# A change to a kernel

A Trainium2 kernel in raw Bass. Each change is traced through the code before it is run; then its result is given, and at the end why.

## The inputs

The reference program's inputs, by name, type and shape:

~~~text
L0_attn_x: float32 [16, 512, 256]
L0_attn_w_q: float32 [16, 256]
L0_attn_b_q: float32 [16]
L0_attn_w_k: float32 [16, 256]
L0_attn_b_k: float32 [16]
L0_ffn_weight: float32 [256, 256]
L1_attn_qkv_w: float32 [256, 768]
L1_attn_c1: float32 []
L1_attn_c2: float32 []
L1_attn_conv1_w: float32 [4, 1, 3]
L1_attn_gn_g: float32 [4]
L1_attn_gn_b: float32 [4]
L1_attn_conv2_w: float32 [1, 4, 3]
L1_attn_conv2_b: float32 [1]
L1_attn_ch_w1: float32 [256, 64]
L1_attn_ch_b1: float32 [64]
L1_attn_ch_w2: float32 [64, 256]
L1_attn_ch_b2: float32 [256]
L1_attn_proj_w: float32 [256, 256]
L1_attn_proj_b: float32 [256]
L1_ffn_shared_w1: float32 [512, 256]
L1_ffn_shared_w2: float32 [256, 512]
L1_ffn_expert_w1: float32 [8, 512, 256]
L1_ffn_expert_w2: float32 [8, 256, 512]
L1_ffn_router_w: float32 [8, 256]
L1_ffn_ln_gamma: float32 [256]
L1_ffn_ln_beta: float32 [256]
~~~

## The kernel

This version passes the check below. Parts that the changes do not touch are left out, as marked.

~~~python
import numpy as np
import concourse.bass as bass
from concourse import mybir
from contextlib import ExitStack
F32 = mybir.dt.float32
F32R = mybir.dt.float32r
F16 = mybir.dt.float16
BF16 = mybir.dt.bfloat16
I32 = mybir.dt.int32
ALU = mybir.AluOpType
ACT = mybir.ActivationFunctionType
AX = mybir.AxisListType
P = 128
B, SEQ, D = 16, 512, 256
TOK = B * SEQ
NT = SEQ // P
# ... lines 17 to 38 left out
assert NEARLY <= -(-(BEARLY * SEQ - NE * (SLOT - 1)) // SLOT)
# ... lines 40 to 46 left out
NGR, NGB, NGS, NGY, NGI = 5, 4, 3, 4, 8
RNE = 12582912.0
NEG = -1e30
# ... lines 50 to 52 left out
OFF = [P * sum(NT - i for i in range(k)) for k in range(NT + 1)]
PER = {
    "proj": 1, "score": NT, "scoreT": NT, "pv": NT, "x1T": DC, "ffn": 2, "x2T": DC, "gate1": 1, "gate2": 1, "dqk": NT,
    "fuse": 1, "u": 2, "nmrow": 1, "hT": 2, "logits": 1, "up": FC, "down": 2,
    "qkhi": 1, "exp": NT, "T1h": DC, "TTh": DC, "nmr": 1, "x1c": NT, "sq2": NT, "x2s": NT, "sq3": NT, "gate_r": 1, "gexp": 1, "PS": 1, "Mh": 1,
    "U": 2, "hn": NT, "HT": 2, "rexp": 1, "silu": FC, "Sh": FC,
    "qklo": 1, "max": NT, "rinv": NT, "x1": NT, "T1l": DC, "x2": 2, "x2p": 1, "TTl": DC,
# ... lines 60 to 63 left out
def at(name, b, i=0):
    return PER[name] * b + i + 1
# ... lines 66 to 68 left out
def program(nc, t, ctx):
    pe, act, dve, pool, sp = nc.tensor, nc.scalar, nc.vector, nc.gpsimd, nc.sync
    here = [-(-nc.sbuf_base // 64) * 64]
    def sb(name, shape, dt=F32):
        size = 4 if dt in (F32, F32R, I32) else 2
        for d in shape[1:]:
            size *= d
        at_ = here[0]
        here[0] = -(-(at_ + size) // 32) * 32
        assert here[0] <= nc.sbuf_usable_end, (name, here[0])
        return nc.alloc_sbuf_tensor_at(name, list(shape), dt, offset=at_, align_bytes=32)
    def ring(name, n, shape, dt=F32):
        return [sb(f"{name}{i}", shape, dt) for i in range(n)]
    banks = [ctx.enter_context(nc.psum_tensor(f"bank{i}", [P, BANK], F32)) for i in range(8)]
    hrec = nc.dram_tensor("hrec", [ROWS, HREC], F32)
    rrec = nc.dram_tensor("rrec", [ROWS, RREC], F32)
    ident = sb("ident", [P, P])
    ident16 = sb("ident16", [P, P], F16)
# ... lines 87 to 93 stand in the diff
    from_prev = sb("from_prev", [P, P])
    from_next = sb("from_next", [P, P])
    edge_prev = sb("edge_prev", [P, P])
    edge_next = sb("edge_next", [P, P])
# ... lines 98 to 118 left out
    W0T = sb("W0T", [P, DC, D], F32R)
# ... lines 120 to 130 left out
    e2s = sb("e2s", [P, NE + 1, D])
# ... lines 132 to 214 left out
    HT = sb("HT", [P, 2, DC, SEQ], F16)
    HN = ring("HN", 2, [P, NT, HREC])
    S = ring("S", 2, [P, SEQ])
    Sh = sb("Sh", [P, FC, SEQ], F16)
    Sl = sb("Sl", [P, FC, SEQ], F16)
# ... lines 220 to 238 left out
    HTx = sb("HTx", [P, 2, DC, SEQ], F16)
# ... lines 240 to 243 left out
    XT = sb("XT", [P, DC, SEQ])
    Qs = sb("Qs", [P, SEQ], F32R)
    Ks = sb("Ks", [P, SEQ], F32R)
    PT = ring("PT", 2, [P, OFF[NT]])
    X = ring("X", 2, [P, NT, D + 1])
    X1 = sb("X1", [P, NT, D])
    T1h = sb("T1h", [P, DC, SEQ], F32R)
    T1l = sb("T1l", [P, DC, SEQ], F32R)
# ... lines 252 to 254 left out
    TTh = sb("TTh", [P, DC, SEQ], F16)
    TTl = sb("TTl", [P, DC, SEQ], F16)
# ... lines 257 to 263 left out
    G_T = ring("G_T", NGB, [P, 2, DC, SLOT], F16)
# ... lines 265 to 310 left out
    m_dd = sb("m_dd", [P, NRUN])
    m_ex = sb("m_ex", [P, NPAIR * NGT])
    m_e8 = sb("m_e8", [P, NPAIR * NGT])
    m_e16 = sb("m_e16", [P, NPAIR * NGT])
# ... lines 315 to 321 stand in the diff
    ).split() + list(PER)
    s = {n: ctx.enter_context(nc.semaphore(n)) for n in names}
    xv = t["x"].rearrange("(b j p) d -> b p j d", j=NT, p=P)
    xTv = t["xT"].rearrange("(c p) (b n) -> b p c n", p=P, n=SEQ)
# ... lines 326 to 368 left out
    def sp_program():
# ... lines 370 to 381 left out
        def load_e1(q):
# ... lines 383 to 385 left out
            if q == 1:
                sp.wait_ge(s["m0"], 5)
            elif q >= 2:
                sp.wait_ge(s["m1"], 5 * q)
            w = t["sw1"] if e == NE else t["ew1"][e]
            sp.dma_start(e1n[:], w.rearrange("(c p) n -> p c n", p=P)).then_inc(s["e0n"], 16)
        def load_e2(q):
# ... lines 393 to 395 left out
            if q >= 1:
                sp.wait_ge(s["m0"], 7 * q + 5)
            w = t["sw2"] if e == NE else t["ew2"][e]
            sp.dma_start((e2n if q else e2n0)[:], w.rearrange("(c p) n -> p c n", p=P)).then_inc(s["e1n"], 16)
        def turn_e1(q):
            if not 0 <= q < NMAP:
                return
            sp.wait_ge(s["m0"], 7 * q + 5)
            sp.dma_start_transpose(E1T[:, expert(q)].rearrange("p f c n -> p (f c) n"), ev1[:]).then_inc(s["et0"], 16)
        def turn_e2(q):
            if not 0 <= q < NMAP:
                return
            sp.wait_ge(s["m1"], 5 * q + 5)
            sp.dma_start_transpose(E2T[:, expert(q)].rearrange("p f (c n) -> p (f c) n", n=P),
                                   ev2[:].rearrange("p f c n -> p (f c n)")).then_inc(s["et1"], 16)
# ... lines 411 to 423 left out
        def pad_rows():
            sp.wait_ge(s["vset"], 1)
# ... lines 426 to 429 left out
        def maxima(b):
            if not NROW <= b < B:
                return
            with nc.allow_non_contiguous_dma(reason="a column of each tile into one row"):
                for j in range(NT):
                    sp.wait_ge(s["max"], at("max", b, j))
                    sp.dma_start(Qs[96:97, j * P:(j + 1) * P].bitcast(F32), NM[b % 2][:, j:j + 1].bitcast(F32)).then_inc(s["nmd"], 16)
# ... lines 437 to 483 left out
        def gload(w):
            if not 0 <= w < NG:
                return
            if w == 0:
# ... lines 488 to 491 left out
                sp.wait_ge(s["x2"], at("x2", B - 1, 1))
# ... lines 493 to 556 left out
    def pe_program():
# ... lines 558 to 566 left out
        def score(b, i):
            if not 0 <= b < B:
                return
            if i == 0:
                pe.wait_ge(s["qklo"], at("qklo", b))
# ... lines 572 to 575 left out
            bk, w = banks[(1, 0)[i % 2]], (i + 1) * P
            pe.matmul(bk[:, 0:w], Qs[:, i * P:(i + 1) * P], Ks[:, 0:w], start=True, stop=False)
            pe.matmul(bk[:, i * P:w], identb[:], maskb[:], start=False, stop=True).then_inc(s["score"], 1)
# ... lines 579 to 585 left out
        def scoreT(b, k):
            if not 0 <= b < B:
                return
            if b < NROW:
                pe.wait_ge(s["nmr"], at("nmr", b))
            else:
                pe.wait_ge(s["nmd"], 16 * NT * (b - NROW + 1))
# ... lines 593 to 606 stand in the diff
            for k in range(i + 1):
                o = OFF[k] + (i - k) * P
                last = pe.matmul(bk[:, 0:D + 1], PT[b % 2][:, o:o + P], X[b % 2][:, k, :], start=k == 0, stop=k == i)
            last.then_inc(s["pv"], 1)
        def x1T(b, c):
# ... lines 612 to 618 left out
            for j in range(NT):
                last = pe.transpose(banks[3][:, j * P:(j + 1) * P], X1[:, j, c * P:(c + 1) * P], ident[:])
            last.then_inc(s["x1T"], 1)
        def ffn(b, i):
            if not 0 <= b < B:
                return
            if b == 0 and i == 0:
                pe.wait_ge(s["W0T"], 1)
            if i == 0:
                pe.wait_ge(s["T1l"], at("T1l", b, 1))
            else:
                pe.wait_ge(s["x2"], at("x2", b, 0))
            for j in (2 * i, 2 * i + 1):
                out = banks[3][:, j % 2 * D:(j % 2 + 1) * D]
                for c in range(DC):
                    pe.matmul(out, T1h[:, c, j * P:(j + 1) * P], W0T[:, c, :], start=c == 0, stop=False)
                    last = pe.matmul(out, T1l[:, c, j * P:(j + 1) * P], W0T[:, c, :], start=False, stop=c == DC - 1)
            last.then_inc(s["ffn"], 1)
        def x2T(b, c):
# ... lines 638 to 642 left out
            for j in range(NT):
                last = pe.transpose(banks[3][:, j * P:(j + 1) * P], X2[b % NX2][:, j, c * P:(c + 1) * P], ident[:])
# ... lines 645 to 663 left out
        def dqk(b, j):
# ... lines 665 to 679 left out
            bk, o = banks[(5, 5, 4, 5)[j]], slice(j * P, (j + 1) * P)
            for c in range(DC):
                pe.matmul(bk[:], TTh[:, c, o], WCh[:, c, :], start=c == 0, stop=False)
                pe.matmul(bk[:], TTh[:, c, o], WCl[:, c, :], start=False, stop=False)
                last = pe.matmul(bk[:], TTl[:, c, o], WCh[:, c, :], start=False, stop=c == DC - 1)
# ... lines 685 to 710 left out
        def nb(g):
# ... lines 712 to 714 left out
            if g >= 1:
                pe.wait_ge(s["e2s"], g + 2)
            if g == B // GB - 1:
                pe.wait_ge(s["guard"], 20)
            pe.matmul(taps[0], from_prev[:], A_tok, start=True, stop=False)
            pe.matmul(taps[0][:, :, 1:NT], edge_prev[:], A_tok[:, :, 0:NT - 1], start=False, stop=True)
            pe.matmul(taps[1], ident[:], A_tok, start=True, stop=True)
# ... lines 722 to 735 left out
        def nb2(g):
# ... lines 737 to 741 left out
            pe.matmul(out2, ident[:], o_t[:, 1], start=False, stop=False)
# ... lines 743 to 751 left out
        def hT(b, k):
# ... lines 753 to 755 left out
            if b == 0:
                pe.wait_ge(s["guard"], 10)
# ... lines 758 to 763 left out
            for j in range(NT):
                last = pe.transpose(banks[6 + k][:, j * P:(j + 1) * P], HN[b % 2][:, j, k * P:(k + 1) * P], ident[:])
# ... lines 766 to 808 left out
        def rank(b):
# ... lines 810 to 816 left out
            if b == BEARLY:
                pe.matmul(total, onesb[:], ACC[b % 2][:], start=True, stop=True)
            if b == B - 1:
                pe.matmul(total, onesb[:], ACC[b % 2][:], start=True, stop=False)
                for j in range(NT):
                    pe.matmul(total, onesb[:], tile(j), start=False, stop=j == NT - 1)
            pe.matmul(o, onesb[0:1, :], ebase[0:1, None, :].to_broadcast([1, NT, NE]), start=True, stop=False)
            pe.matmul(o, before[:], OH[:, b * NT:(b + 1) * NT, :], start=False, stop=False)
            for j in range(NT - 1):
                pe.matmul(o[:, (j + 1) * NE:], onesb[:], tile(j)[:, None, :].to_broadcast([P, NT - 1 - j, NE]), start=False, stop=False)
            pe.matmul(o, onesb[:], ACC[b % 2][:, None, :].to_broadcast([P, NT, NE]), start=False, stop=True).then_inc(s["rank"], 1)
        def w0sum():
            pe.wait_ge(s["rest"], 1)
            pe.matmul(banks[2][:, 0:1], ones[:], wsum[:, 0:1], start=True, stop=True).then_inc(s["w0sum"], 1)
        def w0T():
            pe.wait_ge(s["rest"], 6)
            for c in range(DC):
                for o in range(DC):
                    last = pe.transpose(banks[2][:, c * D + o * P:c * D + (o + 1) * P], w0[:, o, c * P:(c + 1) * P], ident[:])
            last.then_inc(s["w0T"], 1)
        def w_row():
            pe.wait_ge(s["wsc"], 1)
            pe.transpose(banks[5][0:1, 0:P], w_max[:, 0:1], ident[:]).then_inc(s["wscT"], 1)
        def w_all():
            pe.wait_ge(s["wsc"], 2)
            pe.matmul(banks[5][:, 0:1], ones[0:1, :], w_max[0:1, 1:2], start=True, stop=True).then_inc(s["wscB"], 1)
        def m_sum():
            pe.wait_ge(s["wsc"], 12)
            for c in range(DC):
                last = pe.matmul(banks[5][:, 0:1], ones[:], m_abs[:, 2, c:c + 1], start=c == 0, stop=c == DC - 1)
            last.then_inc(s["mscB"], 1)
        def rest_gate():
            pe.wait_ge(s["tiny"], NTINY)
            pe.wait_ge(s["rest"], 9)
            pe.wait_ge(s["W0T"], 1)
# ... lines 852 to 854 left out
        def map_dg(q):
            if not 0 <= q < NMAP:
                return
            pe.wait_ge(s["m1"], 5 * q + 5)
            if q == 1:
                pe.wait_ge(s["e2s"], 1)
            elif q >= 2:
                pe.wait_ge(s["ode"], NO * (q - 1))
            for c in range(DC):
                last = pe.matmul(banks[6 if q < 2 else 2][:, c * P:(c + 1) * P], esc[:, 1, c:c + 1].to_broadcast([P, P]), ident[:], start=True, stop=True)
            last.then_inc(s["dgm"], 1)
# ... lines 866 to 868 left out
        def guard_max(w):
            pe.wait_ge(s["guard"], 10 * w + 1)
            pe.wait_ge(s["et1"], 16 * (NMAP if w else 1))
            if w:
                pe.wait_ge(s["e2s"], NMAP)
            pe.transpose(banks[2 if w else 7][0:1, 0:P], smax[:, NE + 1:NE + 2], ident[:]).then_inc(s["smaxT"], 1)
        def guard_bound(w):
            pe.wait_ge(s["guard"], 10 * w + 3)
            if w == 0:
                pe.wait_ge(s["e2s"], 2)
            pe.matmul(banks[2 if w else 6][:, 0:1], ones[0:1, :], tmp2[0:1, 4:5], start=True, stop=True).then_inc(s["sbound"], 1)
        def guard_bias(w):
            pe.wait_ge(s["guard"], 10 * w + 4)
            pe.wait_ge(s["et0"], 16 * (NMAP if w else 1))
# ... lines 883 to 891 left out
        pe.wait_ge(s["const"], NCONST)
        pe.wait_ge(s["vset"], 4)
        expert_of = {}
        def gTr(w):
# ... lines 896 to 902 left out
            for c in range(DC):
                for j in range(NGT):
                    o = c * SLOT + j * P
                    last = pe.transpose(tr_bank(w)[:, o:o + P], G_h[w % NGR][:, j, c * P:(c + 1) * P], ident[:])
            last.then_inc(s["gTr"], 1)
        def gup(w, i):
# ... lines 909 to 911 left out
            if f0 == 0:
                if w == 0:
                    pe.wait_ge(s["early"], NFIRST)
                    pe.wait_ge(s["guard"], 20)
# ... lines 916 to 933 left out
            bk, gt = up_bank(w, i), G_T[w % NGB]
            for ff in (f0, f0 + 1):
                o = (ff - f0) * SLOT
                for a, b, e in [(0, SLOT, expert_of[w, 0])] if w < NF else [(j * P, (j + 1) * P, expert_of[w, j]) for j in range(NGT)]:
                    for k, (x, c) in enumerate([(x, c) for x in range(2) for c in range(DC)]):
                        last = pe.matmul(bk[:, o + a:o + b], E1T[:, e, ff, c, :],
# ... lines 940 to 959 left out
        w0sum()
        w_all()
        score(0, 0)
        score(0, 1)
        score(0, 2)
        w0T()
        score(0, 3)
# ... lines 967 to 978 stand in the diff
        x1T(0, 0)
        score(1, 0)
        map_dg(0)
        score(1, 1)
# ... lines 983 to 988 left out
        scoreT(1, 0)
        scoreT(1, 1)
        scoreT(1, 2)
        scoreT(1, 3)
# ... lines 993 to 1014 left out
        scoreT(2, 0)
        map_dg(1)
        scoreT(2, 1)
        ffn(1, 1)
        scoreT(2, 2)
        scoreT(2, 3)
# ... lines 1021 to 1050 left out
        scoreT(3, 0)
        u(1, 0)
        gn2(0)
        scoreT(3, 1)
        scoreT(3, 2)
        u(1, 1)
        scoreT(3, 3)
# ... lines 1058 to 1082 left out
        scoreT(4, 0)
        scoreT(4, 1)
        logits(0)
        up(0, 0)
        scoreT(4, 2)
        ffn(3, 1)
        scoreT(4, 3)
# ... lines 1090 to 1130 left out
        scoreT(5, 0)
        u(3, 0)
        gn2(1)
        scoreT(5, 1)
        u(3, 1)
        scoreT(5, 2)
# ... lines 1137 to 1386 left out
    def act_program():
        def qk(b):
# ... lines 1389 to 1391 left out
            if b >= 1:
                act.wait_ge(s["scoreT"], at("scoreT", b - 1, 3))
            act.activation(Qs[0:64, :], banks[0][0:64, :], ACT.Identity, bias=bqk[0:64, :])
            act.activation(Ks[0:64, :], banks[0][64:128, :], ACT.Identity, bias=bqk[64:128, :])
            act.activation(Qs[64:128, :], banks[0][0:64, :], ACT.Identity, bias=bqk[0:64, :]).then_inc(s["qkhi"], 1)
        def exp(b, k):
            if not 0 <= b < B:
                return
            act.wait_ge(s["scoreT"], at("scoreT", b, k))
            if b >= 2:
                act.wait_ge(s["pv"], at("pv", b - 2, 3))
            act.activation(PT[b % 2][:, OFF[k]:OFF[k + 1]], banks[(1, 0)[k % 2]][:, 0:(NT - k) * P], ACT.Exp).then_inc(s["exp"], 1)
        def nmr_(b):
# ... lines 1405 to 1407 left out
            act.activation(Qs[96:97, :], banks[0][0:1, :], ACT.Copy).then_inc(s["nmr"], 1)
        def x1c(b, j):
# ... lines 1410 to 1412 left out
            act.activation(X1[:, j, :], X1[:, j, :], ACT.Identity, bias=mv[0][:, j, 0:1], scale=-1.0).then_inc(s["x1c"], 1)
        def sq2(b, j):
            if not 0 <= b < B:
                return
            act.wait_ge(s["x2"], at("x2", b, j // 2))
            if b * NT + j >= 2:
                act.wait_ge(s["sq2"], NT * b + j - 1)
            if b >= 2 and j == 0:
                act.wait_ge(s["ve1"], b - 1)
            act.activation(junk2[:, j % 2, :], X2[b % NX2][:, j, :], ACT.Square, scale=D ** -0.5 / T_UP,
                           accum_out=SQ2[b % 2][:, j:j + 1]).then_inc(s["sq2"], 1)
        def x2s(b, j):
# ... lines 1425 to 1430 left out
            act.activation(x, x, ACT.Copy, scale=R2[b % 2][:, j:j + 1]).then_inc(s["x2s"], 1)
# ... lines 1432 to 1457 left out
        def gate_r(b):
# ... lines 1459 to 1463 left out
            act.activation(R1[:], banks[4][0:RED, 0:1], ACT.Relu, bias=cb1[:], scale=1.0 / (SEQ * T_UP)).then_inc(s["gate_r"], 1)
        def gexp(b):
# ... lines 1466 to 1468 left out
            act.activation(CHW[:], CHW[:], ACT.Exp, scale=-1.0).then_inc(s["gexp"], 1)
        def PS_(b):
# ... lines 1471 to 1478 left out
            act.activation(PS[:, 1, :], pw[:, 1, :], ACT.Copy, scale=CHW[:, 1:2]).then_inc(s["PS"], 1)
# ... lines 1480 to 1493 left out
        def oexp(g):
# ... lines 1495 to 1497 left out
            act.activation(o_e[:], o_e[:], ACT.Exp, scale=-1.0).then_inc(s["oexp"], 1)
# ... lines 1499 to 1503 left out
        def hn(b, j):
            if not 0 <= b < B:
                return
            if j == 0:
# ... lines 1508 to 1511 left out
                if b < 2:
                    act.wait_ge(s["guard"], 10)
            act.activation(HN[b % 2][:, j, 0:D], X2[b % NX2][:, j, :], ACT.Copy, scale=R3[b % 4][:, 0, j:j + 1]).then_inc(s["hn"], 1)
        def HT_(b, k):
# ... lines 1516 to 1518 left out
            if b == B - 1:
                act.wait_ge(s["guard"], 20)
# ... lines 1521 to 1523 left out
            act.activation(ht(b)[:, 0, k, :], banks[6 + k][:], ACT.Copy, scale=gamc[:, k:k + 1]).then_inc(s["HT"], 1)
        def rexp(b):
# ... lines 1526 to 1528 left out
            act.activation(r_lg[:], r_lg[:], ACT.Exp, scale=hdn[:]).then_inc(s["rexp"], 1)
        def silu(b, f):
# ... lines 1531 to 1535 left out
            act.activation(S[f % 2][:], banks[(7, 6)[f % 2]][:], ACT.Silu, bias=e1b[:, NE, f:f + 1],
                           scale=e1s[:, NE, f:f + 1]).then_inc(s["silu"], 1)
        def Sh_(b, f):
# ... lines 1539 to 1543 left out
            act.activation(Sh[:, f, :], S[f % 2][:], ACT.Copy, scale=sdn[:, 0:1]).then_inc(s["Sh"], 1)
        def map_r0(q):
            if not 0 <= q < NMAP:
                return
            act.wait_ge(s["m0"], 7 * q + 3)
            for c in range(FC):
                last = act.activation(e1n[:, c, :], e1n[:, c, :], ACT.Identity, bias=rne[:, 0:1], scale=esr[:, 0, c:c + 1])
            last.then_inc(s["eround0"], 1)
        def map_r1(q):
            if not 0 <= q < NMAP:
                return
            act.wait_ge(s["m1"], 5 * q + 3)
            w = e2n if q else e2n0
            for c in range(DC):
                last = act.activation(w[:, c, :], w[:, c, :], ACT.Identity, bias=rne[:, 0:1], scale=esr[:, 1, c:c + 1])
            last.then_inc(s["eround1"], 1)
        def map_s(q):
            if not 0 <= q < NMAP:
                return
            act.wait_ge(s["dgm"], q + 1)
            act.activation(e2s[:, expert(q), :], banks[6 if q < 2 else 2][:, 0:D], ACT.Copy).then_inc(s["e2s"], 1)
        def one_r0(g):
            if g >= 0:
                map_r0(g + 2)
# ... lines 1568 to 1573 left out
        def W0T_():
            act.wait_ge(s["rest"], 8)
            for c in range(DC):
                last = act.activation(W0T[:, c, :], banks[2][:, c * D:(c + 1) * D], ACT.Identity, bias=tmp2[:, c:c + 1])
            last.then_inc(s["W0T"], 1)
# ... lines 1579 to 1583 left out
        act.wait_ge(s["vset"], 1)
        act.activation(warm[:], warm[:], ACT.Exp)
        act.wait_ge(s["vset"], 4)
        def gT(w):
# ... lines 1588 to 1592 left out
            for c in range(DC):
                last = act.activation(G_T[w % NGB][:, 0, c, :], tr_bank(w)[:, c * SLOT:(c + 1) * SLOT], ACT.Copy, scale=gamc[:, c:c + 1])
            last.then_inc(s["gT"], 1)
        expert_of = {}
        def gsilu(w, i):
# ... lines 1598 to 1600 left out
            if f0 == 0:
                if w == 0:
                    act.wait_ge(s["early"], NFIRST)
                    act.wait_ge(s["guard"], 20)
# ... lines 1605 to 1618 left out
            bk = up_bank(w, i)
            for ff in (f0, f0 + 1):
                o = (ff - f0) * SLOT
                for a, b, e in [(0, SLOT, expert_of[w, 0])] if w < NF else [(j * P, (j + 1) * P, expert_of[w, j]) for j in range(NGT)]:
                    last = act.activation(G_S[w % NGS][:, ff, a:b], bk[:, o + a:o + b], ACT.Silu, bias=e1b[:, e, ff], scale=e1s[:, e, ff])
                last.then_inc(s["gsilu"], 1)
        def gSh(w):
# ... lines 1626 to 1635 left out
            act.activation(G_Sh[w % NGB], G_S[w % NGS][:], ACT.Copy, scale=sdn[:, 1:2]).then_inc(s["gSh"], 1)
        def gn(w, j):
            if not 0 <= w < NG:
                return
            act.wait_ge(s["gnb"], at("gnb", w))
            yj = G_y[w % NGY][:, j, :]
            act.activation(yj, yj, ACT.Identity, bias=gnb4[w % 4][:, j:j + 1], scale=rstd[w % 4][:, j:j + 1]).then_inc(s["gn"], 1)
# ... lines 1643 to 1653 stand in the diff
        x1c(0, 2)
        qk(1)
        x1c(0, 3)
# ... lines 1657 to 1663 stand in the diff
        sq2(0, 2)
        sq2(0, 3)
        exp(1, 0)
        exp(1, 1)
        exp(1, 2)
        exp(1, 3)
        x2s(0, 0)
# ... lines 1671 to 1676 stand in the diff
        x1c(1, 1)
        x1c(1, 2)
        gate_r(0)
        map_r1(1)
# ... lines 1681 to 1688 left out
        exp(2, 0)
        sq2(1, 0)
        exp(2, 1)
        exp(2, 2)
        exp(2, 3)
# ... lines 1694 to 1718 left out
        map_r0(2)
# ... lines 1720 to 1722 left out
        exp(3, 0)
# ... lines 1724 to 1726 left out
        exp(3, 1)
        exp(3, 2)
        x2s(2, 3)
        exp(3, 3)
# ... lines 1731 to 1742 left out
        for g in range(0, 6):
# ... lines 1744 to 1759 left out
            exp(2 * g + 4, 0)
            exp(2 * g + 4, 1)
            sq3(2 * g + 1, 0)
            exp(2 * g + 4, 2)
            sq2(2 * g + 3, 0)
            sq2(2 * g + 3, 1)
            exp(2 * g + 4, 3)
# ... lines 1767 to 1805 left out
            map_r0(g + 3)
# ... lines 1807 to 1820 left out
            exp(2 * g + 5, 0)
            x2s(2 * g + 4, 3)
            exp(2 * g + 5, 1)
            exp(2 * g + 5, 2)
            exp(2 * g + 5, 3)
# ... lines 1826 to 2034 left out
    def dve_program():
        def mv_(b, j):
            if not 0 <= b < B:
                return
            dve.wait_ge(s["bn0"], NT * b + j + 1)
            if b >= 1:
                dve.wait_ge(s["ve0"], b)
                dve.wait_ge(s["x1c"], at("x1c", b - 1, j))
            dve.bn_aggr(mv[0][:, j, :], bst[0][:, j, :]).then_inc(s["mv0"], 1)
        def ve0(b):
            if not 0 <= b < B:
                return
            dve.wait_ge(s["mv0"], NT * (b + 1))
            if b >= 1:
                dve.wait_ge(s["ve1"], b)
            dve.tensor_scalar(rstd[0][:], mv[0][:, :, 1], LN_EPS / T_UP ** 2, LN_EPS * LN_EPS / T_UP ** 2, ALU.mult, ALU.add).then_inc(s["ve0"], 1)
        def ve1(b):
            if not 0 <= b < B:
                return
            dve.wait_ge(s["sq2"], at("sq2", b, 3))
            dve.wait_ge(s["ve0"], b + 1)
            if b >= 1:
                dve.wait_ge(s["rs1"], b)
            dve.tensor_tensor(rstd[1][:], SQ2[b % 2][:], rstd[0][:], ALU.add).then_inc(s["ve1"], 1)
# ... lines 2059 to 2066 left out
        def qklo(b):
            if not 0 <= b < B:
                return
            dve.wait_ge(s["qkhi"], at("qkhi", b))
            dve.scalar_tensor_tensor(Qs[32:64, :], banks[0][32:64, :], bqk[32:64, :], Qs[32:64, :].bitcast(F32), ALU.add, ALU.subtract)
            dve.scalar_tensor_tensor(Ks[64:96, :], banks[0][64:96, :], bqk[64:96, :], Ks[0:32, :].bitcast(F32),
                                     ALU.add, ALU.subtract).then_inc(s["qklo"], 1)
        def max_(b, i):
            if not 0 <= b < B:
                return
            dve.wait_ge(s["score"], at("score", b, i))
            if b >= 2:
                dve.wait_ge(s["scoreT"], at("scoreT", b - 2, 3))
            dve.tensor_reduce(NM[b % 2][:, i:i + 1], banks[(1, 0)[i % 2]][:, 0:(i + 1) * P], AX.X, ALU.max,
                              negate=True).then_inc(s["max"], 1)
        def rinv(b, i):
            if not 0 <= b < B:
                return
            dve.wait_ge(s["pv"], at("pv", b, i))
            if b >= 2:
                dve.wait_ge(s["x1"], at("x1", b - 2, i))
            dve.reciprocal(RI[b % 2][:, i:i + 1], banks[(1, 0)[i % 2]][:, D:D + 1]).then_inc(s["rinv"], 1)
        def x1(b, i):
            if not 0 <= b < B:
                return
            dve.wait_ge(s["rinv"], at("rinv", b, i))
            if i == 0 and b >= 1:
                dve.wait_ge(s["x1T"], at("x1T", b - 1, 1))
                dve.wait_ge(s["x2"], at("x2", b - 1, 1))
            dve.scalar_tensor_tensor(X1[:, i, :], banks[(1, 0)[i % 2]][:, 0:D], RI[b % 2][:, i:i + 1], X[b % 2][:, i, 0:D],
                                     ALU.mult, ALU.subtract).then_inc(s["x1"], 1)
        def bn0(b, j):
            if not 0 <= b < B:
                return
            dve.wait_ge(s["x1"], at("x1", b, j))
            if b >= 1:
                dve.wait_ge(s["mv0"], NT * (b - 1) + j + 1)
            dve.bn_stats(bst[0][:, j, :], X1[:, j, :]).then_inc(s["bn0"], 1)
        def T1l_(b, c):
            if not 0 <= b < B:
                return
            dve.wait_ge(s["T1h"], at("T1h", b, c))
            dve.tensor_tensor(T1l[:, c, :], banks[3][:], T1h[:, c, :].bitcast(F32), ALU.subtract).then_inc(s["T1l"], 1)
        def x2(b, i):
            if not 0 <= b < B:
                return
            dve.wait_ge(s["ffn"], at("ffn", b, i))
            dve.wait_ge(s["x1c"], at("x1c", b, 2 * i + 1))
            if b >= NX2 and i == 0:
                dve.wait_ge(s["r"], at("r", b - NX2, 1))
                dve.wait_ge(s["hn"], at("hn", b - NX2, 3))
            o = slice(2 * i, 2 * i + 2)
            dve.scalar_tensor_tensor(X2[b % NX2][:, o, :].rearrange("p j d -> p (j d)"), banks[3][:], sc0[:],
                                     X1[:, o, :].rearrange("p j d -> p (j d)"), ALU.mult, ALU.add).then_inc(s["x2"], 1)
# ... lines 2121 to 2250 left out
        def ode(g, k):
# ... lines 2252 to 2254 left out
            bk = banks[2]
# ... lines 2256 to 2470 left out
        def map0(q, k):
            if not 0 <= q < NMAP:
                return
            sc, rs = esc[:, 0, :], esr[:, 0, :]
            if k == 0:
                if q >= 1:
                    dve.wait_ge(s["m0"], 7 * q)
                dve.wait_ge(s["e0n"], 16 * (q + 1))
                ins = dve.tensor_reduce(sc, e1n[:], AX.X, ALU.add, apply_absolute_value=True)
            elif k == 1:
                dve.wait_ge(s["m0"], 7 * q + 1)
                ins = dve.tensor_scalar(sc, sc, 1.0 / D, 1e-5, ALU.mult, ALU.max)
            elif k == 2:
                dve.wait_ge(s["m0"], 7 * q + 2)
                ins = dve.reciprocal(rs, sc)
            elif k == 3:
                dve.wait_ge(s["eround0"], q + 1)
                ins = dve.tensor_scalar(e1n[:], e1n[:], RNE + 1.0, RNE, ALU.min, ALU.subtract)
            elif k == 4:
                dve.wait_ge(s["m0"], 7 * q + 4)
                if q >= 1:
                    dve.wait_ge(s["et0"], 16 * q)
                ins = dve.tensor_scalar(ev1[:], e1n[:].rearrange("p f d -> p (f d)"), -1.0, None, ALU.max)
            elif k == 5:
                if q == 0:
                    dve.wait_ge(s["rest"], NREST)
                ins = dve.tensor_scalar(e1s[:, expert(q), :], sc, hdn[:], None, ALU.mult)
            else:
                ins = dve.tensor_reduce(smax[:, expert(q):expert(q) + 1], sc, AX.X, ALU.max)
            ins.then_inc(s["m0"], 1)
        def map1(q, k):
            if not 0 <= q < NMAP:
                return
            sc, rs = esc[:, 1, 0:DC], esr[:, 1, 0:DC]
            w = e2n if q else e2n0
            if k == 0:
                if q >= 1:
                    dve.wait_ge(s["m1"], 5 * q)
                    dve.wait_ge(s["dgm"], q)
                dve.wait_ge(s["e1n"], 16 * (q + 1))
                ins = dve.tensor_reduce(sc, w[:], AX.X, ALU.add, apply_absolute_value=True)
            elif k == 1:
                dve.wait_ge(s["m1"], 5 * q + 1)
                ins = dve.tensor_scalar(sc, sc, 1.0 / FF, 1e-5, ALU.mult, ALU.max)
            elif k == 2:
                dve.wait_ge(s["m1"], 5 * q + 2)
                ins = dve.reciprocal(rs, sc)
            elif k == 3:
                dve.wait_ge(s["eround1"], q + 1)
                ins = dve.tensor_scalar(w[:], w[:], RNE + 1.0, RNE, ALU.min, ALU.subtract)
            else:
                dve.wait_ge(s["m1"], 5 * q + 4)
                if q >= 1:
                    dve.wait_ge(s["et1"], 16 * q)
                ins = dve.tensor_scalar(ev2[:].rearrange("p f c n -> p c f n"), w[:].rearrange("p c (f n) -> p c f n", n=P), -1.0, None, ALU.max)
            ins.then_inc(s["m1"], 1)
# ... lines 2527 to 2532 left out
        def guard(w, k):
            es = slice(0, NE) if w else slice(NE, NE + 1)
            bk = banks[2 if w else 6]
            if 10 * w + k >= 1:
                dve.wait_ge(s["guard"], 10 * w + k)
            if k == 0:
                dve.wait_ge(s["m0"], 7 * NMAP if w else 7)
                ins = dve.tensor_reduce(smax[:, NE + 1:NE + 2], smax[:, es], AX.X, ALU.max)
            elif k == 1:
                dve.wait_ge(s["smaxT"], w + 1)
# ... lines 2543 to 2545 left out
            elif k == 3:
                dve.wait_ge(s["sbound"], w + 1)
# ... lines 2548 to 2562 left out
            ins.then_inc(s["guard"], 1)
        def scale(k):
            if k >= 1:
                dve.wait_ge(s["wsc"], k)
            if k == 0:
                dve.wait_ge(s["wall"], 16)
                ins = dve.tensor_reduce(w_max[:, 0:1], wall[:, :, 0:2 * D], AX.XY, ALU.max, apply_absolute_value=True)
            elif k == 1:
                dve.wait_ge(s["wscT"], 1)
                ins = dve.tensor_reduce(w_max[0:1, 1:2], banks[5][0:1, 0:P], AX.X, ALU.max)
            elif k == 2:
                dve.wait_ge(s["wscB"], 1)
                ins = dve.tensor_scalar(w_dn[:], banks[5][:, 0:1], 1e-20, None, ALU.max)
            elif k == 3:
                ins = dve.tensor_scalar(w_dn[:].bitcast(I32), w_dn[:].bitcast(I32), 0x7F800000, None, ALU.bitwise_and)
            elif k == 4:
                ins = dve.tensor_scalar(w_dn[:], w_dn[:], 2.0 ** -13, None, ALU.mult)
            elif k == 5:
                ins = dve.reciprocal(w_up[:], w_dn[:])
            elif k == 6:
                ins = dve.tensor_scalar(w_dn[:], w_dn[:], 1.0 / T_UP, None, ALU.mult)
            elif k == 7:
                ins = dve.scalar_tensor_tensor(w_var[:, 0:1], w_dn[:], 0.5, w_dn[:], ALU.mult, ALU.mult)
            elif k == 8:
                ins = dve.tensor_scalar(w_var[:, 1:2], w_var[:, 0:1], 1.0 / (D - 1), None, ALU.mult)
            elif k == 9:
                dve.wait_ge(s["small"], NSMALL)
                ins = dve.tensor_reduce(m_abs[:, 0, :], pw[:], AX.X, ALU.max, apply_absolute_value=True)
            elif k == 10:
                ins = dve.tensor_reduce(m_abs[:, 1, :], wvT[:], AX.X, ALU.max, apply_absolute_value=True)
            elif k == 11:
                ins = dve.tensor_tensor(m_abs[:, 2, :], m_abs[:, 0, :], m_abs[:, 1, :], ALU.mult)
            elif k == 12:
                dve.wait_ge(s["mscB"], 1)
                ins = dve.tensor_scalar(m_dn[:], banks[5][:, 0:1], 1e-20, None, ALU.max)
            elif k == 13:
                ins = dve.tensor_scalar(m_dn[:].bitcast(I32), m_dn[:].bitcast(I32), 0x7F800000, None, ALU.bitwise_and)
            elif k == 14:
                ins = dve.tensor_scalar(m_dn[:], m_dn[:], 2.0 ** -13, None, ALU.mult)
            elif k == 15:
                ins = dve.reciprocal(m_up[:], m_dn[:])
            else:
                ins = dve.tensor_scalar(ones_m[:], ones[:], m_up[:], None, ALU.mult)
            ins.then_inc(s["wsc"], 1)
        def rest(k):
# ... lines 2608 to 2614 left out
            elif k == 1:
                dve.wait_ge(s["w0sum"], 1)
# ... lines 2617 to 2625 left out
            elif k == 6:
                dve.wait_ge(s["w0T"], 1)
# ... lines 2628 to 2675 left out
            elif k == 31:
                ins = dve.memset(onesN[:], 1.0 / (2 * SEQ))
# ... lines 2678 to 2713 left out
        dve.memset(rpad0[:, D:D + 1], LN_EPS).then_inc(s["vset"], 1)
        dve.memset(Qs[:].bitcast(F32), 0.0)
        dve.memset(Ks[:].bitcast(F32), 0.0).then_inc(s["vset"], 1)
        dve.wait_ge(s["vset"], 2)
        dve.memset(Ks[96:97, :].bitcast(F32), 1.0)
        dve.memset(smax[:], 0.0)
        dve.memset(rne[:], RNE)
        dve.wait_ge(s["const"], NCONST)
        dve.tensor_copy(identr[:], ident[:])
        dve.wait_ge(s["wqk"], 16)
        dve.tensor_scalar(wqk[:, :, 0:64], wqk[:, :, 0:64], QK ** -0.5, None, ALU.mult).then_inc(s["vset"], 1)
        dve.wait_ge(s["bqk"], 16)
        dve.tensor_scalar(bqk[0:64, :], bqk[0:64, :], QK ** -0.5, None, ALU.mult).then_inc(s["vset"], 1)
        expert_of = {}
        def gy(w):
# ... lines 2729 to 2745 left out
            if w < NF:
                last = dve.tensor_tensor(G_y[w % NGY][:], sums, e2s[:, expert_of[w, 0], :].to_broadcast([P, NGT, D]), ALU.mult)
            else:
                for j in range(NGT):
                    last = dve.tensor_tensor(G_y[w % NGY][:, j:j + 1, :], sums[:, j:j + 1, :], e2s[:, expert_of[w, j], :], ALU.mult)
# ... lines 2751 to 2791 left out
            dve.scalar_tensor_tensor(G_Sl[w % NGB], G_S[w % NGS][:], sdn[:, 1:2], G_Sh[w % NGB], ALU.mult, ALU.subtract).then_inc(s["gSl"], 1)
        scale(0)
        rest(0)
        map0(0, 0)
# ... lines 2796 to 2921 stand in the diff
        mv_(1, 1)
        TTl_(0, 1)
        mv_(1, 2)
        map1(1, 0)
        rinv(1, 3)
        x1(1, 3)
        map1(1, 1)
        map1(1, 2)
        chw(0, 0)
        bn0(1, 3)
        qks(0, 0)
        mv_(1, 3)
        chw(0, 1)
        map1(1, 3)
        map1(1, 4)
        ve0(1)
        chw(0, 2)
        qks(0, 1)
        qklo(2)
        chw(0, 3)
        T1l_(1, 0)
        max_(2, 0)
        max_(2, 1)
        qks(0, 2)
        max_(2, 2)
        max_(2, 3)
        T1l_(1, 1)
        x2(1, 0)
        Ml_(0)
        qks(0, 3)
        x2(1, 1)
        ve1(1)
        guard(0, 0)
        rinv(2, 0)
        x1(2, 0)
        x2p(0)
        rinv(2, 1)
        bn0(2, 0)
        x1(2, 1)
        rinv(2, 2)
        mv_(2, 0)
        x1(2, 2)
        bn0(2, 1)
        map0(2, 0)
        mv_(2, 1)
        bn0(2, 2)
        TTl_(1, 0)
        mv_(2, 2)
        map0(2, 1)
        rinv(2, 3)
        x1(2, 3)
        bn0(2, 3)
        map0(2, 2)
        mv_(2, 3)
        TTl_(1, 1)
        guard(0, 1)
        x2p(1)
        T1l_(2, 0)
        guard(0, 2)
        qks(1, 0)
        chw(1, 0)
        qklo(3)
        chw(1, 1)
        qks(1, 1)
        guard(0, 3)
        T1l_(2, 1)
        chw(1, 2)
        chw(1, 3)
        max_(3, 0)
# ... lines 2991 to 2993 left out
        guard(0, 4)
        ode(0, 1)
        ode(0, 2)
        x2(2, 0)
        ode(0, 3)
        ode(0, 4)
        max_(3, 1)
        ode(0, 5)
        ode(0, 6)
        guard(0, 5)
        ode(0, 7)
        max_(3, 2)
        max_(3, 3)
        x2(2, 1)
# ... lines 3008 to 3011 left out
        ve0(2)
        ve1(2)
# ... lines 3014 to 3016 left out
        map0(2, 3)
        guard(0, 6)
        map0(2, 4)
        guard(0, 7)
# ... lines 3021 to 3025 left out
        rinv(3, 0)
# ... lines 3027 to 3029 left out
        rinv(3, 1)
# ... lines 3031 to 3035 left out
        rinv(3, 2)
        bn0(3, 0)
        ode(0, 24)
        map0(2, 5)
        bn0(3, 1)
        x1(3, 2)
        TTl_(2, 1)
        mv_(3, 0)
        guard(0, 8)
        ode(0, 25)
        rinv(3, 3)
        ode(0, 26)
        x1(3, 3)
        bn0(3, 2)
        guard(0, 9)
# ... lines 3051 to 3053 left out
        map0(2, 6)
# ... lines 3055 to 3057 left out
        mv_(3, 1)
        qks(2, 0)
        bn0(3, 3)
        mv_(3, 2)
        chw(2, 2)
        mv_(3, 3)
# ... lines 3064 to 3066 left out
        qklo(4)
        qks(2, 1)
        map1(2, 0)
        map1(2, 1)
        max_(4, 0)
        map1(2, 2)
        max_(4, 1)
        T1l_(3, 0)
        qks(2, 2)
        max_(4, 2)
        map1(2, 3)
        max_(4, 3)
        map1(2, 4)
# ... lines 3080 to 3761 left out
    def pool_program():
        def power1(b):
            if not 0 <= b < B:
                return
            pool.wait_ge(s["ve1"], b + 1)
# ... lines 3767 to 3772 stand in the diff
            pool.wait_ge(s["ve2"], b + 1)
            if b >= 4:
                pool.wait_ge(s["hn"], at("hn", b - 4, 3))
                pool.wait_ge(s["r"], at("r", b - 4, 1))
# ... lines 3777 to 3783 left out
        def hid(b):
# ... lines 3785 to 3788 left out
            else:
                pool.wait_ge(s["guard"], 10)
            pool.iota(HN[b % 2][:, :, D].bitcast(I32), pattern=[[P, NT]], base=b * SEQ, channel_multiplier=1).then_inc(s["hid"], 1)
# ... lines 3792 to 3805 left out
                pool.wait_ge(s["rg"], at("rg", b))
            pool.indirect_dma_start(rrec[:], bass.IndirectOffsetOnAxis(pos[b % 2][:, j:j + 1], 0), R[b % 2][:, j, :], None).then_inc(s[f"rrec{b % 2}"], 16)
        def step(ins):
            ins.then_inc(s["const"], 1)
# ... lines 3810 to 3816 stand in the diff
        pool.memset(X[0][:, :, D:D + 1], -1.0)
        ins = pool.memset(X[1][:, :, D:D + 1], -1.0)
        step(ins)
        for m, base in ((ident, 0), (ident16, 0), (identb, 0), (from_prev, 1), (from_next, -1),
                        (edge_prev, -(P - 1)), (edge_next, P - 1)):
            pool.affine_select(out=m[:], in_=m[:], compare_op=ALU.not_equal, fill=1.0, base=base,
# ... lines 3823 to 3830 stand in the diff
        step(pool.iota(part_i[:], pattern=[[0, 1]], base=0, channel_multiplier=1))
        step(pool.tensor_copy(iota_f[:], iota_f[:].bitcast(I32)))
        step(pool.tensor_scalar(desc8[:], iota_f[:, 0:NE], -1.0, float(NE), ALU.mult, ALU.add))
        pool.iota(group_w[:].bitcast(I32), pattern=[[1, NF]], base=0, channel_multiplier=0)
        pool.iota(half_w[:].bitcast(I32), pattern=[[1, NPAIR * NGT]], base=NF * NGT, channel_multiplier=0)
        pool.iota(expert_first[:].bitcast(I32), pattern=[[CAP, NE]], base=0, channel_multiplier=0)
        step(pool.iota(group_first[:].bitcast(I32), pattern=[[SLOT, NF]], base=0, channel_multiplier=0))
# ... lines 3838 to 3856 left out
        def scatter(w, j):
            if not 0 <= w < NG:
                return
            pool.wait_ge(s["gn"], at("gn", w, j))
# ... lines 3861 to 3872 stand in the diff
        hsc(0, 0)
# ... lines 3874 to 3879 stand in the diff
        hid(2)
        for g in range(1, 6):
            power2(2 * g)
            hsc(2 * g - 1, 1)
# ... lines 3884 to 3889 stand in the diff
            rsc(2 * g - 2, 3)
            rsc(2 * g - 1, 0)
            power2(2 * g + 1)
            hid(2 * g + 1)
            rsc(2 * g - 1, 1)
            rsc(2 * g - 1, 2)
            rsc(2 * g - 1, 3)
            hsc(2 * g, 0)
# ... lines 3898 to 3903 stand in the diff
            hid(2 * g + 2)
        rsc(10, 0)
        rsc(10, 1)
        hsc(11, 1)
# ... lines 3908 to 4021 left out
def kernel(**inputs):
# ... lines 4023 to 4052 left out
    return r.results[0]["out"].reshape(B, SEQ, D)
~~~

## The check

Each version is built for the chip and then run in the instruction-level simulator with its race detector on. The run must end, and the outputs must be finite and agree with the reference within bounds. A version can fail by a data race, a semaphore race, a deadlock, NaN or inf, wrong values, a read of memory that it has not written, or a refusal by the build. The simulator fills memory that was never written with NaN and refuses most reads of bytes that still belong to an earlier tile.

## Change 1, to the kernel above

~~~diff
--- before.py
+++ after.py
@@ -87,7 +87,6 @@
     identb = sb("identb", [P, P], BF16)
     identr = sb("identr", [P, P], F32R)
     maskb = sb("maskb", [P, P], BF16)
-    maskbT = sb("maskbT", [P, P], BF16)
     ones = sb("ones", [P, P])
     onesb = sb("onesb", [P, P], BF16)
     before = sb("before", [P, P], BF16)
@@ -315,7 +314,7 @@
     m_off = sb("m_off", [P, NPAIR * NGT])
     names = (
         "X0 X1 XT wall small tiny zero hrec0 hrec1 rrec0 rrec1 e0n e1n gath0 gath1 gath2 gath3 gath4 gatr0 gatr1 gatr2 gatr3 gatr4 hpads rpads gid out0 out1 out2 out3 "
-        "const pset vset rest w0sum w0T W0T m0 m1 eround0 eround1 et0 et1 dgm e2s guard smaxT sbound "
+        "const sel vset rest w0sum w0T W0T m0 m1 eround0 eround1 et0 et1 dgm e2s guard smaxT sbound "
         "ode nb gn1 gn2 nb2 osum gnr oexp oexp2 "
         "nmd bn0 bng mv0 mvg ve0 ve1 ve2 veg rs1 rs2 rsg csum bias padrow wqk bqk w0l "
         "early sort mixed wsc wscT wscB mscB "
@@ -593,14 +592,14 @@
             if k >= 2:
                 pe.wait_ge(s["exp"], at("exp", b, k - 2))
             bk, w, t = banks[(1, 0)[k % 2]], (NT - k) * P, slice(k * P, (k + 1) * P)
-            pe.matmul(bk[:, 0:w], Ks[:, t], Qs[:, k * P:SEQ], start=True, stop=False)
-            pe.matmul(bk[:, 0:P], identb[:], maskbT[:], start=False, stop=True).then_inc(s["scoreT"], 1)
+            pe.matmul(bk[:, 0:w], Ks[:, t], Qs[:, k * P:SEQ], start=True, stop=True).then_inc(s["scoreT"], 1)
         def pv(b, i):
             if not 0 <= b < B:
                 return
             if i == 0:
                 pe.wait_ge(s[f"X{b % 2}"], 16 * (b // 2 + 1))
             pe.wait_ge(s["exp"], at("exp", b, i + 2 if i < 2 else 3))
+            pe.wait_ge(s["sel"], NT * b + i + 1)
             if i >= 2:
                 pe.wait_ge(s["x1"], at("x1", b, i - 2))
             bk = banks[(1, 0)[i % 2]]
@@ -967,12 +966,12 @@
         nmrow(0)
         scoreT(0, 0)
         scoreT(0, 1)
-        m_sum()
         scoreT(0, 2)
         scoreT(0, 3)
         pv(0, 0)
         pv(0, 1)
         pv(0, 2)
+        m_sum()
         rest_gate()
         pv(0, 3)
         proj(1)
@@ -1643,11 +1642,11 @@
         qk(0)
         map_r0(0)
         nmr_(0)
-        W0T_()
         exp(0, 0)
         exp(0, 1)
         exp(0, 2)
         exp(0, 3)
+        W0T_()
         map_r1(0)
         x1c(0, 0)
         x1c(0, 1)
@@ -1657,7 +1656,6 @@
         T1h_(0, 0)
         map_s(0)
         T1h_(0, 1)
-        map_r0(1)
         sq2(0, 0)
         sq2(0, 1)
         nmr_(1)
@@ -1671,6 +1669,7 @@
         x2s(0, 1)
         x2s(0, 2)
         x2s(0, 3)
+        map_r0(1)
         TTh_(0, 0)
         TTh_(0, 1)
         x1c(1, 0)
@@ -2796,126 +2795,126 @@
         rest(1)
         scale(1)
         map0(0, 1)
+        rest(2)
+        map0(0, 2)
+        rest(3)
+        rest(4)
+        qklo(0)
+        rest(5)
+        max_(0, 0)
+        scale(2)
+        max_(0, 1)
+        scale(3)
+        scale(4)
+        max_(0, 2)
+        scale(5)
+        scale(6)
+        max_(0, 3)
         map1(0, 0)
-        scale(2)
-        rest(2)
-        qklo(0)
-        scale(3)
-        rest(3)
-        map0(0, 2)
-        scale(4)
-        rest(4)
-        scale(5)
-        max_(0, 0)
-        rest(5)
-        scale(6)
-        max_(0, 1)
+        map1(0, 1)
+        map1(0, 2)
+        rest(6)
+        rest(7)
         scale(7)
-        max_(0, 2)
         scale(8)
-        rest(6)
+        map0(0, 3)
+        map0(0, 4)
+        rest(8)
+        rest(9)
+        rinv(0, 0)
+        x1(0, 0)
         scale(9)
-        rest(7)
-        max_(0, 3)
-        rest(8)
+        bn0(0, 0)
+        mv_(0, 0)
         scale(10)
-        rest(9)
         scale(11)
-        map0(0, 3)
+        rinv(0, 1)
+        x1(0, 1)
         rest(10)
-        map0(0, 4)
+        bn0(0, 1)
+        rest(11)
+        mv_(0, 1)
+        rinv(0, 2)
+        x1(0, 2)
+        rest(12)
+        bn0(0, 2)
+        mv_(0, 2)
+        rest(13)
+        rinv(0, 3)
+        x1(0, 3)
         scale(12)
-        rest(11)
-        map1(0, 1)
+        bn0(0, 3)
         scale(13)
-        rest(12)
-        map1(0, 2)
+        mv_(0, 3)
         scale(14)
-        rest(13)
+        map1(0, 3)
         scale(15)
+        map1(0, 4)
+        scale(16)
         rest(14)
-        rinv(0, 0)
-        scale(16)
         rest(15)
-        x1(0, 0)
         rest(16)
         rest(17)
-        rinv(0, 1)
         rest(18)
-        x1(0, 1)
+        qklo(1)
         rest(19)
-        map1(0, 3)
+        T1l_(0, 0)
         rest(20)
         rest(21)
-        bn0(0, 0)
+        max_(1, 0)
+        T1l_(0, 1)
         rest(22)
-        mv_(0, 0)
+        max_(1, 1)
         rest(23)
-        rinv(0, 2)
         rest(24)
-        x1(0, 2)
         rest(25)
-        bn0(0, 1)
+        x2(0, 0)
+        max_(1, 2)
         rest(26)
-        mv_(0, 1)
+        max_(1, 3)
+        ve0(0)
         rest(27)
-        rinv(0, 3)
+        x2(0, 1)
         rest(28)
-        x1(0, 3)
         rest(29)
         rest(30)
-        bn0(0, 2)
         rest(31)
+        ve1(0)
+        map0(1, 0)
         rest(32)
+        map0(1, 1)
         rest(33)
-        mv_(0, 2)
+        map0(1, 2)
         rest(34)
-        bn0(0, 3)
         rest(35)
         rest(36)
         rest(37)
-        mv_(0, 3)
         rest(38)
-        map1(0, 4)
         rest(39)
         rest(40)
-        qklo(1)
+        rinv(1, 0)
         rest(41)
         rest(42)
+        rinv(1, 1)
+        x1(1, 0)
         rest(43)
-        T1l_(0, 0)
         rest(44)
         rest(45)
-        rest(46)
-        rest(47)
-        rest(48)
-        rest(49)
-        max_(1, 0)
-        map0(0, 5)
-        map0(0, 6)
-        T1l_(0, 1)
-        map0(1, 0)
-        max_(1, 1)
-        map0(1, 1)
-        map0(1, 2)
-        x2(0, 0)
-        max_(1, 2)
-        max_(1, 3)
-        ve0(0)
-        x2(0, 1)
-        map0(1, 3)
-        map0(1, 4)
-        ve1(0)
-        rinv(1, 0)
-        rinv(1, 1)
-        x1(1, 0)
-        map0(1, 5)
         x1(1, 1)
         bn0(1, 0)
         mv_(1, 0)
+        map0(1, 3)
+        rest(46)
+        map0(1, 4)
+        rest(47)
         TTl_(0, 0)
+        rest(48)
+        rest(49)
+        map0(0, 5)
+        map0(0, 6)
         rinv(1, 2)
         x1(1, 2)
+        map0(1, 5)
         bn0(1, 1)
         bn0(1, 2)
         map0(1, 6)
@@ -3767,6 +3766,13 @@
             if b >= 2:
                 pool.wait_ge(s["x2s"], at("x2s", b - 2, 3))
             pool.tensor_tensor(R2[b % 2][:], rstd[1][:], mhalf[:, 0:NT], ALU.pow).then_inc(s["rs1"], 1)
+        def select(b, k):
+            if not 0 <= b < B:
+                return
+            pool.wait_ge(s["exp"], at("exp", b, k))
+            tile = PT[b % 2][:, OFF[k]:OFF[k] + P]
+            pool.affine_select(out=tile, in_=tile, compare_op=ALU.is_ge, fill=0.0, base=0,
+                               pattern=[[1, P]], channel_multiplier=-1).then_inc(s["sel"], 1)
         def power2(b):
             if not 0 <= b < B:
                 return
@@ -3810,7 +3816,7 @@
             n[0] += 1
             pool.wait_ge(s["const"], n[0])
         n = [0]
-        for m, v in ((ident, 0.0), (ident16, 0.0), (identb, 0.0), (maskb, 0.0), (maskbT, 0.0), (ones, 1.0), (onesb, 1.0),
+        for m, v in ((ident, 0.0), (ident16, 0.0), (identb, 0.0), (maskb, 0.0), (ones, 1.0), (onesb, 1.0),
                      (before, 0.0), (from_prev, 0.0), (from_next, 0.0), (edge_prev, 0.0), (edge_next, 0.0),
                      (mhalf, -0.5)):
             pool.memset(m[:], v)
@@ -3823,8 +3829,6 @@
                                pattern=[[-1, P]], channel_multiplier=1)
         pool.affine_select(out=maskb[:], in_=maskb[:], compare_op=ALU.is_ge, fill=NEG, base=0,
                            pattern=[[-1, P]], channel_multiplier=1)
-        pool.affine_select(out=maskbT[:], in_=maskbT[:], compare_op=ALU.is_ge, fill=NEG, base=0,
-                           pattern=[[1, P]], channel_multiplier=-1)
         pool.affine_select(out=before[:], in_=before[:], compare_op=ALU.is_ge, fill=1.0, base=0,
                            pattern=[[-1, P]], channel_multiplier=1)
         pool.iota(iota_f[:].bitcast(I32), pattern=[[1, NE]], base=0, channel_multiplier=0)
@@ -3861,12 +3865,32 @@
             pool.wait_ge(s["gid"], w + 1)
             pool.indirect_dma_start(t["out"], bass.IndirectOffsetOnAxis(Gid[w % NGI][:, j:j + 1], 0),
                                     G_y[w % NGY][:, j, :], None, bounds_check=TOK - 1, oob_is_err=False).then_inc(s[f"out{w % NGY}"], 16)
+        select(0, 0)
+        select(0, 1)
+        select(0, 2)
+        select(0, 3)
         power1(0)
+        select(1, 0)
+        select(1, 1)
+        select(1, 2)
+        select(1, 3)
+        select(2, 0)
+        select(2, 1)
+        select(2, 2)
+        select(2, 3)
         power1(1)
         power1(2)
         gnr(0)
+        select(3, 0)
+        select(3, 1)
+        select(3, 2)
+        select(3, 3)
         hid(0)
         power2(0)
+        select(4, 0)
+        select(4, 1)
+        select(4, 2)
+        select(4, 3)
         power1(3)
         power2(1)
         hid(1)
@@ -3874,6 +3898,10 @@
         power1(4)
         hsc(0, 1)
         gnr(1)
+        select(5, 0)
+        select(5, 1)
+        select(5, 2)
+        select(5, 3)
         hsc(0, 2)
         hsc(0, 3)
         hsc(1, 0)
@@ -3884,6 +3912,10 @@
             hsc(2 * g - 1, 2)
             rsc(2 * g - 2, 0)
             hsc(2 * g - 1, 3)
+            select(2 * g + 4, 0)
+            select(2 * g + 4, 1)
+            select(2 * g + 4, 2)
+            select(2 * g + 4, 3)
             power1(2 * g + 3)
             rsc(2 * g - 2, 1)
             rsc(2 * g - 2, 2)
@@ -3898,6 +3930,10 @@
             power1(2 * g + 4)
             hsc(2 * g, 1)
             gnr(g + 1)
+            select(2 * g + 5, 0)
+            select(2 * g + 5, 1)
+            select(2 * g + 5, 2)
+            select(2 * g + 5, 3)
             hsc(2 * g, 2)
             hsc(2 * g, 3)
             hsc(2 * g + 1, 0)
~~~

### Trace

1. Hunks in order.
   - `maskbT` is deleted from SBUF (256 bytes per partition freed).
   - In `names`, `pset` becomes `sel`.
   - `scoreT` loses its second matmul. The first becomes `start=True, stop=True`, on banks 1/0.
   - `pv` gains a wait on `sel`.
   - PE: `m_sum()` (bank 5) moves from between `scoreT(0, 1)` and `scoreT(0, 2)` to after `pv(0, 2)`.
   - ACT: `W0T_()` (reads bank 2) moves after `exp(0, 3)`, and `map_r0(1)` moves after `x2s(0, 3)`.
   - DVE: the opening order of `rest`, `scale`, `map0`, `map1` and the block 0/1 work is rewritten. Semaphores `rest`, `wsc`, `m0`, `m1` are involved.
   - Pool: new `select(b, k)` on `PT[b % 2]`, incrementing `sel`; the `maskbT` memset and affine_select are removed; `select` calls are inserted in the main order.

2. Mask semantics. The old matmul added NEG in the first P columns of the `scoreT` bank, where key p exceeds query f. The new `affine_select` has `pattern=[[1, P]]`, `channel_multiplier=-1`, `is_ge`, so it keeps f - p >= 0 and fills 0.0 elsewhere. That is the same set of entries, now zeroed after Exp. The columns `OFF[k]:OFF[k] + P` are the diagonal block of key tile k. Is the operand legal? PT is F32 in SBUF, which Pool can reach, and PSUM is not involved. For a masked pair, Exp now sees a score minus a maximum that did not include it. This can exceed 0, and only beyond about 88 would it overflow. Moderate scores give no inf. Input scales are not printed, so a small risk stays.

3. Ordering of PT. `exp(b, k)` writes, then `select` waits `s["exp"]` >= 4b+k+1 and writes. `pv(b, i)` waits `sel` >= 4b+i+1. For b=0, i=0, it reads block 0 only, and `sel` >= 1 covers `select(0, 0)`. For b=7, i=2 the wait is 31. It reads the diagonal of k=2 plus off-diagonal parts of k=0 and 1, which `exp` alone writes. For b=15, i=3 the wait is 64 = 16*4. Could `exp(b)` overwrite PT while `select(b-2)` still writes? `act.wait_ge(s["pv"], at("pv", b - 2, 3))` follows a matmul that waited for `sel` 4(b-2)+4, so the chain is closed by that line.

4. PSUM in `scoreT`. One matmul with start set overwrites `bk[:, 0:w]`, and the increment now sits on that matmul. The removed matmul carried no waits. The widest write is 512 fp32, one bank.

5. `m_sum` and bank 5. Users here are `w_all`, `scale(2)` (reads after `wscB`) and `m_sum`, which waits `wsc` >= 12. New DVE order puts `scale(11)` after `rinv(0, 0)`, `x1(0, 0)`, `bn0(0, 0)`, `mv_(0, 0)`. Those need `pv(0, 0)`, issued on PE ahead of `m_sum`. `pv(0, 2)` needs `x1(0, 0)`, also available. `scale(12)` waits `mscB` after `x1(0, 3)`. That needs `pv(0, 3)`, behind `m_sum` and `rest_gate` on PE. `rest_gate` needs `rest` >= 9, reached by `rest(8)` before `rinv(0, 0)`, and `W0T` >= 1. No cycle appears.

6. `W0T_()` waits `rest` >= 8, met by `rest(7)`. `rest(6)` waits `w0T`, which PE issues after `score(0, 2)` with `rest` >= 6, and `rest(5)` precedes `max_(0, 0)`. `exp(0, 3)` ahead of it needs `scoreT(0, 3)`, which needs neither `W0T` nor `m_sum` in the printed lines. This closes.

7. DVE `map0` counting. Every `map0` call ends in `ins.then_inc(s["m0"], 1)`. New order up to the second map: `map0(0, 0)`, `map0(0, 1)`, `map0(0, 2)`, `map0(0, 3)`, `map0(0, 4)`. That makes m0 = 5. Can each be passed? `map0(0, 3)` waits `eround0` >= 1 from `map_r0(0)`, which waits m0 >= 3, so yes.
   The next `map0` in the new list is `map0(1, 0)`, after `ve1(0)`. Where are `map0(0, 5)` and `map0(0, 6)`? The diff removes them from just before `T1l_(0, 1)` and re-adds them after `rest(49)`, behind `map0(1, 0)` to `map0(1, 4)`.

8. What does `map0(1, 0)` wait for? With q=1, k=0: `if q >= 1: dve.wait_ge(s["m0"], 7 * q)`, which is m0 >= 7. Only five increments have been issued ahead of it. The two missing ones are on the same in-order DVE queue behind this wait. Before the change, the order had `map0(0, 5)` and `map0(0, 6)` ahead of it, giving exactly 7, so the count needs no other source. The constants `7 * q + 5` and `7 * q + 3` used by SP and ACT agree with one increment per call. The load side adds nothing: `load_e1(1)` waits m0 >= 5, which is met, so `e0n` is not the blocker.

9. Consequence. VectorE stops at `map0(1, 0)` with m0 = 5. ACT later stops at `map_r0(1)`, waiting m0 >= 10. PE reaches `pv(1, 0)`/`pv(1, 1)`, and `rinv(1, 0)` never runs, so `pv(1, 2)` waits on `x1` for ever. Nothing outside DVE can release it. Even if passed, `map0(1, 1)` would want 8 with the same ordering fault.

10. `map1` calls: (0,0),(0,1),(0,2) then (0,3),(0,4), and later (1,0), in sequence with m1 steps 5q+k. `map1(0, 3)` needs `eround1`, from `map_r1(0)` on ACT after `W0T_()`, which waits m1 >= 3. That is satisfied.

11. Pool order. `select(1, *)` and `select(2, *)` stand before `power1(1)`. `exp(2, *)` sits after `x2s(0, *)`, served by `power1(0)`. Parts of `x2s` and `TTh_` waits are left out, so no further claim is made there. `maskbT` has no remaining printed reader.

12. Weighing. The select path is ordered and the moved PE and ACT items close. The `m0` wait of 7 with only 5 increments ahead of it in the same queue is certain on every schedule. It comes early in the run, before any output is written. No race was found on the path up to that point. The forecast is a deadlock on VectorE at `map0(1, 0)`.

Verdict before the run: it deadlocks (chance of passing: 2 in 100).

### Result

The version deadlocked.

~~~text
DeadlockException: Deadlock detected!
simulate(): machine quiescent with 34 timeline(s) still parked — deadlock:
  core 0 I-10711: parked on SemWait { wait: SyncWait { sync_type: semaphore, id: 137, ant_name: Some("m0"), wait_mode: sem_ge_imm, wait_value: Some(10), wait_reg: None }, receive_overhead_ns: 8 }
  core 0 I-15513: parked on SemWait { wait: SyncWait { sync_type: semaphore, id: 137, ant_name: Some("m0"), wait_mode: sem_ge_imm, wait_value: Some(7), wait_reg: None }, receive_overhead_ns: 11 }
[cut]
~~~

## Trying a fix

Step 8 found it. The message's `m0` wait of 7 is `map0(1, 0)` on DVE, with `map0(0, 5)` and `map0(0, 6)` queued behind it; the wait of 10 is ACT's `map_r0(1)`. The repair must put all seven steps `map0(0, 0)` to `map0(0, 6)` ahead of `map0(1, 0)`, and `map0(1, 2)` ahead of `TTl_(0, 0)`.

~~~diff
--- before.py
+++ after.py
@@ -2881,9 +2881,6 @@
         rest(31)
         ve1(0)
-        map0(1, 0)
         rest(32)
-        map0(1, 1)
         rest(33)
-        map0(1, 2)
         rest(34)
         rest(35)
@@ -2904,13 +2901,16 @@
         bn0(1, 0)
         mv_(1, 0)
-        map0(1, 3)
         rest(46)
-        map0(1, 4)
         rest(47)
-        TTl_(0, 0)
         rest(48)
         rest(49)
         map0(0, 5)
         map0(0, 6)
+        map0(1, 0)
+        map0(1, 1)
+        map0(1, 2)
+        map0(1, 3)
+        map0(1, 4)
+        TTl_(0, 0)
         rinv(1, 2)
         x1(1, 2)
~~~

`map0(0, 5)` keeps its place after `rest(49)`, so its `NREST` wait is met; `m0` then reaches 7 before `map0(1, 0)` and 10 before `map0(1, 3)` needs `map_r0(1)`. `TTl_(0, 0)` stays behind them, as `TTh_(0, 0)` follows `map_r0(1)` on ACT. The main risk is a second cycle in left-out waits, likely around `select(3, 0)` behind `gnr(0)` on Pool, or a race over `PT`. Chance of passing: 77 in 100.

The patched version passed the check.

The run confirms the repaired order under the simulator; the patched version was not run on a chip. The patch cures the fault and keeps `select`. It gives up the interleaving of `map0(1, 0)` to `map0(1, 4)` with the `rest` calls that follow `ve1(0)`. Moving `rest(32)` to `rest(49)`, `map0(0, 5)` and `map0(0, 6)` up to just after `ve1(0)`, ahead of `map0(1, 0)`, was another possible order; it rests on waits of those `rest` calls that are left out. That `TTl_(0, 0)` waits for `TTh_(0, 0)` is a guess at left-out lines.

## Why change 1 failed

A count can satisfy `dve.wait_ge(s["m0"], 7 * q)` only through increments that do not stand behind that wait on the same in-order queue. Before the change, the order of the `map0` calls protected the wait.

A chip would hang too (not run): the Trainium skill's page on debugging hangs lists an unsatisfiable set of semaphore waits as a usual cause of a kernel-level hang.

The trace in hindsight. The forecast was right, and by the real cause. Steps 7 and 8 decided it and hold; step 9's value for `map_r0(1)` matches the message.

Step 5 is false where it says of bank 5 "Users here are `w_all`, `scale(2)` (reads after `wscB`) and `m_sum`". The printed code also has `w_row` writing and `scale(1)` and `scale(12)` reading `banks[5]`, and `dqk` writes it too.

Step 2's doubt about the exponent is settled for the check's inputs by the patched version, which keeps `select` and passed. Step 9's stopping point for PE passes over left-out parts of the PE order.

To carry over. When calls that share one counting semaphore are reordered on an in-order engine queue, recount the increments issued ahead of each absolute wait such as `7 * q`. An increment queued behind the wait on the same engine can never satisfy it.
